# A change to a kernel

A Trainium2 kernel in raw Bass for eight cores. Each change is traced through the code before it is run; then its result is given, and at the end why.

## The inputs

The reference program's inputs, by name, type and shape, before any split over the cores:

~~~text
L0_attn_x: float32 [8, 2048, 1024]
L0_attn_fwd_a_logit: float32 [1024]
L0_attn_fwd_Wx: float32 [1024, 1024]
L0_attn_fwd_bx: float32 [1024]
L0_attn_fwd_Wgx: float32 [1024, 1024]
L0_attn_fwd_bgx: float32 [1024]
L0_attn_fwd_Wga: float32 [1024, 1024]
L0_attn_fwd_bga: float32 [1024]
L0_attn_fwd_Wo: float32 [1024, 1024]
L0_attn_fwd_bo: float32 [1024]
L0_attn_bwd_a_logit: float32 [1024]
L0_attn_bwd_Wx: float32 [1024, 1024]
L0_attn_bwd_bx: float32 [1024]
L0_attn_bwd_Wgx: float32 [1024, 1024]
L0_attn_bwd_bgx: float32 [1024]
L0_attn_bwd_Wga: float32 [1024, 1024]
L0_attn_bwd_bga: float32 [1024]
L0_attn_bwd_Wo: float32 [1024, 1024]
L0_attn_bwd_bo: float32 [1024]
L0_attn_ld_W: float32 [1024, 1024]
L0_attn_ld_b: float32 [1024]
L0_ffn_weights: float32 [1024, 1024]
L0_ffn_scale: float32 [1024]
L0_ffn_bias: float32 [1024]
~~~

## The kernel

This version passes the check below. Lines that stand in the diff are not repeated here, as marked.

~~~python
import numpy as np
import concourse.bass as bass
import concourse.mybir as mybir
from concourse.bass_utils import run_bass_kernel_spmd
F32 = mybir.dt.float32
BF16 = mybir.dt.bfloat16
AF = mybir.ActivationFunctionType
ALU = mybir.AluOpType
D = 1024
# ... lines 10 to 105 stand in the diff
    s_gelu = sem("s_gelu")
    s_p2 = sem("s_p2")
    s_xb = sem("s_xb")
    s_gx = sem("s_gx")
    s_ga = sem("s_ga")
    s_sig = sem("s_sig")
    s_a = sem("s_a")
    s_asq = sem("s_asq")
    s_t = sem("s_t")
# ... lines 115 to 188 stand in the diff
        for oc in range(CH):
            e.wait_ge(d_wx[oc], 16)
            e.dma_start(A4.ap()[:, 8192 + oc * 1024: 8192 + (oc + 1) * 1024], slab("Wxb", oc)
                        ).then_inc(d_wx[8 + oc], 16)
        for n in range(16):
            o = n % CH
            names = ("Wgxf", "Wgaf") if n < 8 else ("Wgxb", "Wgab")
            if n >= 2:
                e.wait_ge(s_gx, n - 1)
            e.dma_start(slab_ap[n % 2], slab(names[0], o)).then_inc(d_slab[n % 2], 16)
# ... lines 199 to 230 stand in the diff
            e.wait_ge(d_wx[n], 16)
            for k in range(CH):
# ... lines 233 to 239 stand in the diff
        for n in range(16):
            xb = A2 if n < CH else A3
            for g in range(2):
                if n == 0:
                    e.wait_ge(s_xb, 15 + g)
                else:
                    e.wait_ge(s_sig, 2 * (n - 1) + g + 1)
# ... lines 247 to 384 stand in the diff
        for i in range(2 * CH):
            c, hh = i // 2, i % 2
            e.wait_ge(d_xp[i % 8], 16 * (i // 8 + 1))
# ... lines 388 to 523 stand in the diff
        e.wait_ge(s_dvec, 1)
        e.tensor_scalar_mul(dvec_sb[:, 16:24], dvec_sb[:, 16:24], 0.5).then_inc(s_dvec, 1)
# ... lines 526 to 531 stand in the diff
            e.wait_ge(s_sig, 2 * n + 2)
            if n >= 2:
                e.wait_ge(s_scan, n - 1)
            e.tensor_single_scalar(ab_ap[p], ga_ap[p], dvec_sb[:, 8 * d + o: 8 * d + o + 1], ALU.mult
                                   ).then_inc(s_a, 1)
            e.tensor_mul(gx_ap[p], gx_ap[p], (A2 if d == 0 else A3).ap()[:, o * 2048:(o + 1) * 2048]
                         ).then_inc(s_gxx, 1)
            e.wait_ge(s_gxx, n + 1)
            e.wait_ge(s_t, n + 1)
            e.tensor_mul(gx_ap[p], gx_ap[p], tb_ap[p]).then_inc(s_xin, 1)
            e.wait_ge(s_xin, n + 1)
            hv = (A1 if d == 0 else A2).ap()[:, o * 2048:(o + 1) * 2048]
            if d == 0:
                e.tensor_tensor_scan(hv, ab_ap[p], gx_ap[p], 0.0, ALU.mult, ALU.add).then_inc(s_scan, 1)
# ... lines 546 to 655 stand in the diff
            tensor_program(e)
        @block.vector
        def _(e):
            vector_program(e)
        @block.scalar
        def _(e):
            scalar_program(e)
        @block.sync
        def _(e):
            sync_program(e)
        @block.gpsimd
        def _(e):
            gpsimd_program(e)
    nc.finalize()
    return nc
_NC_CACHE = {}
def _blocked(w):
    return np.ascontiguousarray(
        w.reshape(8, 128, 8, 128).transpose(1, 2, 0, 3).reshape(128, 8192))
def kernel(L0_attn_x, L0_attn_fwd_a_logit, L0_attn_fwd_Wx, L0_attn_fwd_bx,
           L0_attn_fwd_Wgx, L0_attn_fwd_bgx, L0_attn_fwd_Wga, L0_attn_fwd_bga,
           L0_attn_fwd_Wo, L0_attn_fwd_bo, L0_attn_bwd_a_logit, L0_attn_bwd_Wx,
           L0_attn_bwd_bx, L0_attn_bwd_Wgx, L0_attn_bwd_bgx, L0_attn_bwd_Wga,
           L0_attn_bwd_bga, L0_attn_bwd_Wo, L0_attn_bwd_bo, L0_attn_ld_W,
           L0_attn_ld_b, L0_ffn_weights, L0_ffn_scale, L0_ffn_bias):
    x = np.asarray(L0_attn_x, dtype=np.float32)
    assert x.shape == (B, S, D)
    if "nc" not in _NC_CACHE:
        _NC_CACHE["nc"] = build_program()
    nc = _NC_CACHE["nc"]
    wmap = {
        "Wxf": _blocked(np.asarray(L0_attn_fwd_Wx, np.float32)),
        "Wxb": _blocked(np.asarray(L0_attn_bwd_Wx, np.float32)),
        "Wgxf": _blocked(np.asarray(L0_attn_fwd_Wgx, np.float32)),
        "Wgxb": _blocked(np.asarray(L0_attn_bwd_Wgx, np.float32)),
        "Wgaf": _blocked(np.asarray(L0_attn_fwd_Wga, np.float32)),
        "Wgab": _blocked(np.asarray(L0_attn_bwd_Wga, np.float32)),
        "Wof": _blocked(np.asarray(L0_attn_fwd_Wo, np.float32)),
        "Wob": _blocked(np.asarray(L0_attn_bwd_Wo, np.float32)),
        "Wld": _blocked(np.asarray(L0_attn_ld_W, np.float32)),
        "Wffn": _blocked(np.ascontiguousarray(np.asarray(L0_ffn_weights, np.float32).T)),
    }
    vecs = np.zeros((128, 8 * len(VEC_NAMES)), np.float32)
    vv = {
        "af": L0_attn_fwd_a_logit, "ab": L0_attn_bwd_a_logit,
        "bxf": L0_attn_fwd_bx, "bxb": L0_attn_bwd_bx,
        "bgxf": L0_attn_fwd_bgx, "bgxb": L0_attn_bwd_bgx,
        "bgaf": L0_attn_fwd_bga, "bgab": L0_attn_bwd_bga,
        "bof": L0_attn_fwd_bo, "bob": L0_attn_bwd_bo,
        "ldb": L0_attn_ld_b, "fsc": L0_ffn_scale, "fbi": L0_ffn_bias,
    }
    for nm, v in vv.items():
# ... lines 708 to 718 stand in the diff
~~~

## The check

Each version is built for the chip and then run in the instruction-level simulator with its race detector on. The run must end, and the outputs must be finite and agree with the reference within bounds. A version can fail by a data race, a semaphore race, a deadlock, NaN or inf, wrong values, a read of memory that it has not written, or a refusal by the build. The simulator fills memory that was never written with NaN and refuses most reads of bytes that still belong to an earlier tile. The race detector takes semaphore waits and drains, with what follows from them, as order. Queue order serves between TensorE's matmuls and transposes, except in the row-tile case below; on another engine it does not order a compute instruction's write after an earlier compute instruction's read, whatever the distance. It also counts as data races, when nothing orders them, two engines on one PSUM bank and 32-partition quadrant, reads included; two matmuls from different row tiles of one tiling mode into one bank and quadrant; and two Pool instructions in which different Q7 cores both read or both write the same 16 partitions, the cores being counted from each operand's start partition. A wait on an engine's compute instruction covers its earlier compute instructions. Most reads of SBUF or PSUM bytes last written under another tensor's name are refused, padding included.

## Change 1, to the kernel above

~~~diff
--- before.py
+++ after.py
@@ -10,96 +10,92 @@
 S = 2048
 B = 8
 CH = 8
-HF = S // 2
 NT = 4
 EPS = 1e-5
 VEC_NAMES = ["af", "ab", "bxf", "bxb", "bgxf", "bgxb", "bgaf", "bgab",
              "bof", "bob", "ldb", "fsc", "fbi"]
 VCOL = {n: i * 8 for i, n in enumerate(VEC_NAMES)}
 W_NAMES = ["Wxf", "Wxb", "Wgxf", "Wgxb", "Wgaf", "Wgab", "Wof", "Wob", "Wld", "Wffn"]
+TAIL = [("WO", 0), ("LD", 0), ("WO", 1), ("FF", 0), ("LD", 1), ("WO", 2),
+        ("FF", 1), ("LD", 2), ("WO", 3), ("LD", 3), ("FF", 2), ("FF", 3)]
+NORMS = [st for st in TAIL if st[0] != "WO"]
+LN_OF = {st: i for i, st in enumerate(NORMS)}
 def build_program():
     nc = bass.Bass("TRN2", target_bir_lowering=False)
-    x_hbm = nc.dram_tensor("x", [D, S], F32, kind="ExternalInput")
+    x_hbm = nc.dram_tensor("x", [128, 4 * 4096], F32, kind="ExternalInput")
     w_hbm = {}
     for wn in W_NAMES:
         w_hbm[wn] = nc.dram_tensor(wn, [128, CH * D], F32, kind="ExternalInput")
     vecs_hbm = nc.dram_tensor("vecs", [128, 8 * len(VEC_NAMES)], F32, kind="ExternalInput")
-    out_hbm = nc.dram_tensor("out", [D, S], F32, kind="ExternalOutput")
+    out_hbm = nc.dram_tensor("out", [128, 4 * 4096], F32, kind="ExternalOutput")
     A1 = nc.alloc_sbuf_tensor("A1", [128, 16384], BF16)
     A2 = nc.alloc_sbuf_tensor("A2", [128, 16384], BF16)
     A3 = nc.alloc_sbuf_tensor("A3", [128, 16384], BF16)
     A4 = nc.alloc_sbuf_tensor("A4", [128, 16384], BF16)
-    A5 = nc.alloc_sbuf_tensor("A5", [128, 26624], BF16)
+    A5 = nc.alloc_sbuf_tensor("A5", [128, 16384], BF16)
+    SL = nc.alloc_sbuf_tensor("SL", [128, 4096], BF16)
+    WO = nc.alloc_sbuf_tensor("WO", [128, 16384], BF16)
+    sq_sb = nc.alloc_sbuf_tensor("sq_sb", [128, 3 * 512], BF16)
+    c_sb = nc.alloc_sbuf_tensor("c_sb", [128, 2 * 512], F32)
     vecs_sb = nc.alloc_sbuf_tensor("vecs_sb", [128, 8 * len(VEC_NAMES)], F32)
     dvec_sb = nc.alloc_sbuf_tensor("dvec_sb", [128, 48], F32)
-    ones_sb = nc.alloc_sbuf_tensor("ones_sb", [128, 1], BF16)
-    onesf_sb = nc.alloc_sbuf_tensor("onesf_sb", [1, 128], F32)
-    onesb_sb = nc.alloc_sbuf_tensor("onesb_sb", [1, 128], BF16)
-    srbf = nc.alloc_sbuf_tensor("srbf", [1, 4096], BF16)
-    srows = nc.alloc_sbuf_tensor("srows", [1, 4112], F32)
-    psA = nc.alloc_psum_tensor("psA", [128, 2048], F32)
-    psB = nc.alloc_psum_tensor("psB", [128, 2048], F32)
-    ps_half = [psA, psB]
+    ones_sb = nc.alloc_sbuf_tensor("ones_sb", [128, 128], BF16)
+    ps = nc.alloc_psum_tensor("ps", [128, 4096], F32)
     def f32v(arena, byte_off, n):
         return arena.ap()[:, byte_off // 2: byte_off // 2 + 2 * n].bitcast(F32)
-    R1, R2, R3, R4, R5, R6 = 0, 16384, 24576, 32768, 36864, 45056
     def vcol(nm, o):
         return vecs_sb[:, VCOL[nm] + o: VCOL[nm] + o + 1]
-    def ps_ap(slot, lo, hi):
-        base = (slot % 2) * 1024
-        return ps_half[slot // 2].ap()[:, base + lo: base + hi]
-    def bc_ap(slot):
-        return bass.AP(ps_half[slot // 2], (slot % 2) * 1024, [[2048, 128], [0, 2], [1, 1024]])
+    def bank(b, n=1):
+        return ps.ap()[:, b * 512:(b + n) * 512]
+    def bank_twice(b):
+        return bass.AP(ps, b * 512, [[4096, 128], [0, 2], [1, 512]])
     def wtile(base_ap, o, k):
         return base_ap[:, o * 1024 + k * 128: o * 1024 + (k + 1) * 128]
     def slab(wn, o):
         return w_hbm[wn].ap()[:, o * 1024:(o + 1) * 1024]
-    eps_ap = srows.ap()[0:1, 4096:4097]
-    xp_ap = ([f32v(A5, R1 + 4096 * i, 1024) for i in range(4)] +
-             [f32v(A5, R3, 1024), f32v(A5, R3 + 4096, 1024),
-              f32v(A5, R5, 1024), f32v(A5, R5 + 4096, 1024)])
-    A4f = A4.ap().bitcast(F32)
-    gx_ap = [A4f[:, 0:2048], f32v(A5, R1, 2048)]
-    ga_ap = [A4f[:, 2048:4096], f32v(A5, R1 + 8192, 2048)]
-    ab_ap = [A4f[:, 4096:6144], f32v(A5, R3, 2048)]
-    tb_ap = [A4f[:, 6144:8192], f32v(A5, R5, 2048)]
-    slab_ap = [A5.ap()[:, 8192 + i * 1024: 8192 + (i + 1) * 1024] for i in range(4)]
-    wob_ap = slab_ap
-    wof_ap = [A5.ap()[:, R6 // 2 + i * 1024: R6 // 2 + (i + 1) * 1024] for i in range(4)]
-    wt_ap = [f32v(A5, R6, 1024), f32v(A5, R6 + 4096, 1024)]
-    xc_ap = [f32v(A5, R1 + 4096 * i, 1024) for i in range(4)]
-    u_ap = [f32v(A5, R3, 1024), f32v(A5, R3 + 4096, 1024)]
-    rsq_ap = [A5.ap()[:, R4 // 2: R4 // 2 + 1024], A5.ap()[:, R4 // 2 + 1024: R4 // 2 + 2048]]
-    x1bf = A2.ap()
-    rsq6_ap = [x1bf[:, 8192 + k * 1024: 8192 + (k + 1) * 1024] for k in range(CH)]
-    rsq8_ap = [A4.ap()[:, k * 1024:(k + 1) * 1024] for k in range(CH)]
-    r2bf_ap = [A5.ap()[:, R1 // 2 + k * 1024: R1 // 2 + (k + 1) * 1024] for k in range(CH)]
-    r2f = [A3.ap().bitcast(F32), A1.ap().bitcast(F32)]
-    out_ap = [f32v(A5, R5, 1024), f32v(A5, R5 + 4096, 1024)]
-    out3 = f32v(A5, R5, 2048).rearrange("p (c t) -> p c t", c=2)
-    ln2u3 = f32v(A5, R6, 2048).rearrange("p (c t) -> p c t", c=2)
-    srow = [srows.ap()[0:1, i * 1024:(i + 1) * 1024] for i in range(4)]
-    hi_ap = [srbf.ap()[0:1, 0:1024], srbf.ap()[0:1, 2048:3072]]
-    lo_ap = [srbf.ap()[0:1, 1024:2048], srbf.ap()[0:1, 3072:4096]]
-    albe_ap = [f32v(A5, R2, 1024), f32v(A5, R2 + 4096, 1024)]
-    def albe_bc(i):
-        return albe_ap[i].unsqueeze(1).to_broadcast((128, 2, 1024))
-    def r1view(h):
-        return A1.ap()[:, h * 8192:(h + 1) * 8192]
-    def x1view(h):
-        return A2.ap()[:, h * 8192:(h + 1) * 8192]
+    def pair(ap2):
+        return ap2.rearrange("p (c t) -> p c t", c=2)
+    eps_ap = dvec_sb[:, 40:41]
+    xp_ap = [f32v(A5, 4096 * i, 1024) for i in range(8)]
+    gx_ap = [f32v(A4, 0, 2048), f32v(A5, 0, 2048)]
+    ga_ap = [f32v(A4, 8192, 2048), f32v(A5, 8192, 2048)]
+    ab_ap = [f32v(A4, 16384, 2048), f32v(A5, 16384, 2048)]
+    tb_ap = [f32v(A4, 24576, 2048), f32v(A5, 24576, 2048)]
+    slab_ap = [SL.ap()[:, i * 1024:(i + 1) * 1024] for i in range(4)]
+    wt_ap = [f32v(SL, 0, 1024), f32v(SL, 4096, 1024)]
+    wof, wob = WO.ap()[:, 0:8192], WO.ap()[:, 8192:16384]
+    wld, wsg = A3.ap()[:, 0:8192], A3.ap()[:, 8192:16384]
+    def xq(q, k, n=1):
+        return f32v(A4, (q % 2) * 16384 + k * 2048, 512 * n)
+    def g2(k):
+        return A5.ap()[:, k * 512:(k + 1) * 512]
+    def r1(q, k, n=1):
+        base = A5.ap()[:, 4096:8192] if q < 3 else A2.ap()[:, 0:4096]
+        return base[:, k * 512:(k + n) * 512]
+    def r2(q, k, n=1):
+        return f32v(A5, 16384 + k * 2048, 512 * n) if q < 3 else f32v(A1, k * 2048, 512 * n)
+    def sq1(i):
+        return sq_sb.ap()[:, (i % 3) * 512:(i % 3 + 1) * 512]
+    def sq2(i):
+        return SL.ap()[:, (i % 4) * 512:(i % 4 + 1) * 512]
+    def r2b(i):
+        return SL.ap()[:, 2048 + (i % 4) * 512: 2048 + (i % 4 + 1) * 512]
+    def cv(ln):
+        return c_sb.ap()[:, (ln % 2) * 512:(ln % 2 + 1) * 512]
+    def cv_twice(ln):
+        return cv(ln).unsqueeze(1).to_broadcast((128, 2, 512))
+    def mean_bank(st):
+        return 4 if st[0] == "LD" or st == NORMS[-1] else 6
     sem = nc.alloc_semaphore
     d_vecs = sem("d_vecs")
     d_xp = [sem(f"d_xp{i}") for i in range(8)]
     d_wx = [sem(f"d_wx{i}") for i in range(16)]
     d_slab = [sem(f"d_slab{i}") for i in range(4)]
-    d_wof = [sem(f"d_wof{i}") for i in range(4)]
-    d_wob = [sem(f"d_wob{i}") for i in range(4)]
+    d_wo = [sem(f"d_wo{i}") for i in range(16)]
     d_wld = [sem(f"d_wld{i}") for i in range(8)]
     d_wt = [sem(f"d_wt{i}") for i in range(2)]
-    d_xc = [sem(f"d_xc{i}") for i in range(4)]
-    d_out = [sem(f"d_out{i}") for i in range(2)]
-    d_last = [sem(f"d_last{i}") for i in range(8)]
+    d_xq = [sem(f"d_xq{i}") for i in range(4)]
+    d_out = [sem(f"d_out{i}") for i in range(4)]
     s_const = sem("s_const")
     s_ae = sem("s_ae")
     s_dvec = sem("s_dvec")
@@ -115,74 +111,67 @@
     s_gxx = sem("s_gxx")
     s_xin = sem("s_xin")
     s_scan = sem("s_scan")
-    s_wof = sem("s_wof")
-    s_wob = sem("s_wob")
+    s_sgn = sem("s_sgn")
+    s_wo = sem("s_wo")
     s_u = sem("s_u")
     s_g2 = sem("s_g2")
+    s_xx = sem("s_xx")
     s_ld = sem("s_ld")
-    s_xx = sem("s_xx")
     s_r1 = sem("s_r1")
-    s_sq = sem("s_sq")
+    s_sq1 = sem("s_sq1")
     s_st = sem("s_st")
-    s_sgn = sem("s_sgn")
     s_msq = sem("s_msq")
-    s_nmean = sem("s_nmean")
     s_var = sem("s_var")
     s_lnv = sem("s_lnv")
     s_rstd = sem("s_rstd")
-    s_hi = sem("s_hi")
-    s_lo = sem("s_lo")
-    s_bc = sem("s_bc")
-    s_albe = sem("s_albe")
-    s_be = sem("s_be")
-    s_ap = sem("s_ap")
+    s_d1 = sem("s_d1")
     s_x1 = sem("s_x1")
     s_ff = sem("s_ff")
     s_rl = sem("s_rl")
-    s_rl2 = sem("s_rl2")
     s_r2 = sem("s_r2")
     s_r2b = sem("s_r2b")
+    s_sq2 = sem("s_sq2")
+    s_d2 = sem("s_d2")
     s_o = sem("s_o")
+    def store(e, q, pk):
+        e.wait_ge(s_o, 4 * q + pk + 1)
+        e.dma_start(out_hbm.ap()[:, q * 4096 + pk * 1024: q * 4096 + (pk + 1) * 1024], r2(q, 2 * pk, 2)
+                    ).then_inc(d_out[pk], 16)
     def sync_program(e):
         e.dma_start(vecs_sb[:], vecs_hbm.ap()).then_inc(d_vecs, 16)
         for i in range(0, 2 * CH, 2):
-            c, hh = i // 2, i % 2
             if i >= 8:
                 e.wait_ge(s_gelu, i - 7)
-            e.dma_start(xp_ap[i % 8], x_hbm.ap()[c * 128:(c + 1) * 128, hh * 1024:(hh + 1) * 1024]
-                        ).then_inc(d_xp[i % 8], 16)
-        for n in range(2 * CH):
-            o, h = n % CH, n // CH
-            if n < 3:
-                e.wait_ge(s_scan, 16)
-            else:
-                e.wait_ge(s_u, max(n - 3, 1))
-            e.dma_start(xc_ap[n % 4], x_hbm.ap()[o * 128:(o + 1) * 128, h * HF:(h + 1) * HF]
-                        ).then_inc(d_xc[n % 4], 16)
-        for n in range(2 * CH):
-            o, h = n % CH, n // CH
-            if n < 4:
-                e.wait_ge(s_u, 13 + n)
-            else:
-                e.wait_ge(s_xx, n - 3)
-            e.dma_start(xc_ap[n % 4], x_hbm.ap()[o * 128:(o + 1) * 128, h * HF:(h + 1) * HF]
-                        ).then_inc(d_xc[n % 4], 16)
-            oc = n - 3
-            if 0 <= oc < CH:
+            load_xp(e, i)
+        e.wait_ge(s_scan, 15)
+        for q in range(2):
+            load_xq(e, q)
+            for oc in range(4 * q, 4 * q + 4):
                 if oc < 2:
-                    e.wait_ge(s_wof, 14 + 2 * oc)
+                    e.wait_ge(s_gx, 16)
+                    e.wait_ge(s_ga, 16)
                 else:
                     e.wait_ge(s_sgn, oc - 1)
                 e.dma_start(wt_ap[oc % 2], slab("Wffn", oc)).then_inc(d_wt[oc % 2], 16)
+        e.wait_ge(s_r1, 8)
+        load_xq(e, 2)
         for pk in range(4):
-            e.wait_ge(s_o, pk + 1)
-            k = 2 * pk
-            e.dma_start(out_hbm.ap()[k * 128:(k + 1) * 128, 0:HF], out_ap[0]).then_inc(d_out[0], 16)
-        for pk in range(4):
-            e.wait_ge(s_o, 4 + pk + 1)
-            k = 2 * pk + 1
-            e.dma_start(out_hbm.ap()[k * 128:(k + 1) * 128, HF:S],
-                        r2f[0][:, k * 1024:(k + 1) * 1024]).then_inc(d_last[k], 16)
+            store(e, 0, pk)
+        e.wait_ge(s_r1, 16)
+        load_xq(e, 3)
+        for q in range(1, 3):
+            for pk in range(4):
+                store(e, q, pk)
+        for pk in range(0, 4, 2):
+            store(e, 3, pk)
+    def load_xp(e, i):
+        c, hh = i // 2, i % 2
+        src = x_hbm.ap().rearrange("p (q k t) -> p q k t", q=4, k=8)[:, 2 * hh:2 * hh + 2, c, :]
+        e.dma_start(xp_ap[i % 8].rearrange("p (q t) -> p q t", q=2), src).then_inc(d_xp[i % 8], 16)
+    def load_xq(e, q):
+        for a in range(2):
+            e.dma_start(xq(q, 4 * a, 4), x_hbm.ap()[:, q * 4096 + a * 2048: q * 4096 + (a + 1) * 2048]
+                        ).then_inc(d_xq[2 * (q % 2) + a], 16)
     def gpsimd_program(e):
         for oc in range(CH):
             e.dma_start(A4.ap()[:, oc * 1024:(oc + 1) * 1024], slab("Wxf", oc)).then_inc(d_wx[oc], 16)
@@ -199,32 +188,22 @@
             if n >= 2:
                 e.wait_ge(s_ga, n - 1)
             e.dma_start(slab_ap[2 + n % 2], slab(names[1], o)).then_inc(d_slab[2 + n % 2], 16)
-        for m in range(4):
-            q = m % 2
-            for j in range(4):
-                if m > 0:
-                    e.wait_ge(s_wof, 4 * (m - 1) + j + 1)
-                e.dma_start(wof_ap[j], slab("Wof", q * 4 + j)).then_inc(d_wof[j], 16)
-            for j in range(4):
-                if m == 0:
-                    e.wait_ge(s_gx if j < 2 else s_ga, 15 + j % 2)
-                else:
-                    e.wait_ge(s_wob, 4 * (m - 1) + j + 1)
-                e.dma_start(wob_ap[j], slab("Wob", q * 4 + j)).then_inc(d_wob[j], 16)
-            if m < 2:
-                for j in range(4):
-                    oc = m * 4 + j
-                    if oc == 0:
-                        e.wait_ge(s_scan, 15)
-                    e.dma_start(A4.ap()[:, oc * 1024:(oc + 1) * 1024], slab("Wld", oc)).then_inc(d_wld[oc], 16)
-        for pk in range(4):
-            e.wait_ge(s_o, pk + 1)
-            k = 2 * pk + 1
-            e.dma_start(out_hbm.ap()[k * 128:(k + 1) * 128, 0:HF], out_ap[1]).then_inc(d_out[1], 16)
+            e.dma_start(WO.ap()[:, n * 1024:(n + 1) * 1024], slab("Wof" if n < 8 else "Wob", o)
+                        ).then_inc(d_wo[n], 16)
+        e.wait_ge(s_ga, 16)
+        e.wait_ge(s_gxx, 16)
+        for oc in range(CH):
+            e.dma_start(wtile_slab(wld, oc), slab("Wld", oc)).then_inc(d_wld[oc], 16)
+        for q in range(4):
+            for k in range(CH):
+                e.wait_ge(s_u, 8 * q + k + 1)
+                e.tensor_scalar(xq(q, k), xq(q, k), 2.0, vcol("ldb", k), ALU.mult, ALU.add).then_inc(s_xx, 1)
+    def wtile_slab(base, oc):
+        return base[:, oc * 1024:(oc + 1) * 1024]
     def tensor_program(e):
         for n in range(16):
             d, o = n // CH, n % CH
-            ps = ps_half[n % 2]
+            b0 = 4 * (n % 2)
             wv = A4.ap()[:, 8192 * d: 8192 * (d + 1)]
             if n >= 2:
                 e.wait_ge(s_xb, n - 1)
@@ -233,7 +212,7 @@
                 for t in range(NT):
                     if n == 0 and t % 2 == 0:
                         e.wait_ge(s_gelu, 2 * k + t // 2 + 1)
-                    mm = e.matmul(ps.ap()[:, t * 512:(t + 1) * 512], wtile(wv, o, k),
+                    mm = e.matmul(bank(b0 + t), wtile(wv, o, k),
                                   A1.ap()[:, k * 2048 + t * 512: k * 2048 + (t + 1) * 512],
                                   start=k == 0, stop=k == CH - 1)
             mm.then_inc(s_p2, 1)
@@ -247,138 +226,89 @@
                 e.wait_ge(d_slab[2 * g + n % 2], 16 * (n // 2 + 1))
                 for k in range(CH):
                     for t in range(NT):
-                        mm = e.matmul(ps_half[g].ap()[:, t * 512:(t + 1) * 512],
-                                      slab_ap[2 * g + n % 2][:, k * 128:(k + 1) * 128],
+                        mm = e.matmul(bank(4 * g + t), slab_ap[2 * g + n % 2][:, k * 128:(k + 1) * 128],
                                       xb.ap()[:, k * 2048 + t * 512: k * 2048 + (t + 1) * 512],
                                       start=k == 0, stop=k == CH - 1)
                 mm.then_inc(s_ga if g else s_gx, 1)
+        def stats(st, o):
+            ln, q = LN_OF[st], st[1]
+            if o == 0 and ln >= 2:
+                prev = [s for s in NORMS[:ln] if mean_bank(s) == mean_bank(st)][-1]
+                e.wait_ge(s_d1 if prev[0] == "LD" else s_d2, 4 * (prev[1] + 1))
+            mb = mean_bank(st)
+            if st[0] == "LD":
+                e.wait_ge(s_r1, 8 * q + o + 1)
+                e.matmul(bank(mb), ones_sb.ap(), r1(q, o), start=o == 0, stop=o == CH - 1)
+                e.wait_ge(s_sq1, 8 * q + o + 1)
+                e.matmul(bank(mb + 1), ones_sb.ap(), sq1(8 * q + o), start=o == 0, stop=o == CH - 1
+                         ).then_inc(s_st, 1)
+            else:
+                e.wait_ge(s_r2b, 8 * q + o + 1)
+                e.matmul(bank(mb), ones_sb.ap(), r2b(8 * q + o), start=o == 0, stop=o == CH - 1)
+                e.wait_ge(s_sq2, 8 * q + o + 1)
+                e.matmul(bank(mb + 1), ones_sb.ap(), sq2(8 * q + o), start=o == 0, stop=o == CH - 1
+                         ).then_inc(s_st, 1)
+        def hcol(arena, q, k):
+            return arena.ap()[:, k * 2048 + q * 512: k * 2048 + (q + 1) * 512]
+        def bank_free(i, o):
+            st, po = (TAIL[i], o - 4) if o >= 4 else (TAIL[i - 1], o + 4)
+            done = {"WO": s_g2, "LD": s_r1, "FF": s_rl}[st[0]]
+            e.wait_ge(done, 8 * st[1] + po + 1)
         e.wait_ge(s_scan, 8)
-        for m in range(4):
-            h, q = m // 2, m % 2
-            for j in range(4):
-                if m == 0:
-                    e.wait_ge(s_sig, 31 + j // 2)
+        for o in range(CH):
+            e.wait_ge(s_sig, 31 + o // 4)
+            e.wait_ge(d_wo[o], 16)
+            for k in range(CH):
+                e.matmul(bank(o), wtile(wof, o, k), hcol(A1, 0, k), start=k == 0, stop=False)
+        for o in range(CH):
+            e.wait_ge(d_wo[8 + o], 16)
+            for k in range(CH):
+                if o == 0:
+                    e.wait_ge(s_scan, 8 + k + 1)
+                mm = e.matmul(bank(o), wtile(wob, o, k), hcol(A2, 0, k), start=False, stop=k == CH - 1)
+            mm.then_inc(s_wo, 1)
+        e.wait_ge(s_const, 1)
+        for i in range(1, len(TAIL)):
+            st = TAIL[i]
+            kind, q = st
+            before = TAIL[i - 1]
+            for o in range(CH):
+                if i == 1 and o < 4:
+                    e.wait_ge(s_g2, o + 5)
                 else:
-                    e.wait_ge(s_u, 4 * (m - 1) + j + 1)
-                e.wait_ge(d_wof[j], 16 * (m + 1))
-                for k in range(CH):
-                    for t in range(2):
-                        mm = e.matmul(ps_ap(j, t * 512, (t + 1) * 512), wof_ap[j][:, k * 128:(k + 1) * 128],
-                                      A1.ap()[:, k * 2048 + h * HF + t * 512: k * 2048 + h * HF + (t + 1) * 512],
-                                      start=k == 0, stop=False)
-                mm.then_inc(s_wof, 1)
-            for j in range(4):
-                e.wait_ge(d_wob[j], 16 * (m + 1))
-                for k in range(CH):
-                    if m == 0 and j == 0:
-                        e.wait_ge(s_scan, 8 + k + 1)
-                    for t in range(2):
-                        mm = e.matmul(ps_ap(j, t * 512, (t + 1) * 512), wob_ap[j][:, k * 128:(k + 1) * 128],
-                                      A2.ap()[:, k * 2048 + h * HF + t * 512: k * 2048 + h * HF + (t + 1) * 512],
-                                      start=False, stop=k == CH - 1)
-                mm.then_inc(s_wob, 1)
-        def sums(src, slot, k, sem_inc):
-            for t in range(2):
-                mm = e.matmul(ps_ap(slot, t * 512, (t + 1) * 512)[0:1, :], ones_sb.ap()[:],
-                              src[:, t * 512:(t + 1) * 512], start=k == 0, stop=k == CH - 1)
-            if sem_inc:
-                mm.then_inc(s_st, 1)
-        def ld_block(n):
-            h, o = n // CH, n % CH
-            if n < 2:
-                e.wait_ge(s_u, 13 + n)
-            else:
-                e.wait_ge(s_r1, n - 1)
-            if h == 0:
-                e.wait_ge(d_wld[o], 16)
-            if o == 0:
-                e.wait_ge(s_g2, 8 * (h + 1))
-            for k in range(CH):
-                for t in range(2):
-                    mm = e.matmul(ps_ap(o % 2, t * 512, (t + 1) * 512), wtile(A4.ap()[:, 0:8192], o, k),
-                                  A3.ap()[:, k * 2048 + h * HF + t * 512: k * 2048 + h * HF + (t + 1) * 512],
-                                  start=k == 0, stop=k == CH - 1)
-            mm.then_inc(s_ld, 1)
-        def stats1(h, o):
-            if o == 0 and h == 0:
-                e.wait_ge(s_const, 4)
-                e.wait_ge(s_u, 16)
-            if o == 0 and h == 1:
-                e.wait_ge(s_albe, 2)
-            e.wait_ge(s_r1, h * CH + o + 1)
-            sums(r1view(h)[:, o * 1024:(o + 1) * 1024], 2, o, False)
-            e.wait_ge(s_sq, h * CH + o + 1)
-            sums(rsq_ap[o % 2] if h == 0 else rsq6_ap[o], 3, o, True)
-        def bcast(t, i):
-            e.wait_ge(s_hi, 2 * t + i + 1)
-            for c in range(2):
-                e.matmul(ps_ap(2 + i, c * 512, (c + 1) * 512), onesb_sb.ap()[:],
-                         hi_ap[i][:, c * 512:(c + 1) * 512], start=True, stop=False)
-            e.wait_ge(s_lo, 2 * t + i + 1)
-            for c in range(2):
-                mm = e.matmul(ps_ap(2 + i, c * 512, (c + 1) * 512), onesb_sb.ap()[:],
-                              lo_ap[i][:, c * 512:(c + 1) * 512], start=False, stop=True)
-            mm.then_inc(s_bc, 1)
-        def bcast32(r, slot):
-            for c in range(2):
-                mm = e.matmul(ps_ap(slot, c * 512, (c + 1) * 512), onesf_sb.ap()[:],
-                              srow[r][:, c * 512:(c + 1) * 512], start=True, stop=True)
-            mm.then_inc(s_bc, 1)
-        for o in range(CH):
-            ld_block(o)
-            if o >= 2:
-                stats1(0, o - 2)
-        stats1(0, 6)
-        stats1(0, 7)
-        for o in range(CH):
-            ld_block(8 + o)
-            if o == 1:
-                bcast(0, 0)
-            if o == 2:
-                bcast(0, 1)
-            if o >= 4:
-                stats1(1, 2 * (o - 4))
-                stats1(1, 2 * (o - 4) + 1)
-        for h in range(2):
-            for o in range(CH):
-                n = h * CH + o
-                if n < 2:
-                    e.wait_ge(s_r1, 15 + n)
-                    e.wait_ge(s_sgn, 8)
+                    bank_free(i, o)
+                if kind == "WO":
+                    for k in range(CH):
+                        e.matmul(bank(o % 4), wtile(wof, o, k), hcol(A1, q, k), start=k == 0, stop=False)
+                    for k in range(CH):
+                        mm = e.matmul(bank(o % 4), wtile(wob, o, k), hcol(A2, q, k), start=False,
+                                      stop=k == CH - 1)
+                    mm.then_inc(s_wo, 1)
+                elif kind == "LD":
+                    if q == 0:
+                        e.wait_ge(d_wld[o], 16)
+                    for k in range(CH):
+                        if o == 0:
+                            e.wait_ge(s_g2, 8 * q + k + 1)
+                        mm = e.matmul(bank(o % 4), wtile(wld, o, k), g2(k), start=k == 0, stop=k == CH - 1)
+                    mm.then_inc(s_ld, 1)
                 else:
-                    e.wait_ge(s_rl, n - 1)
-                for k in range(CH):
-                    if o == 0 and k % 2 == 0:
-                        e.wait_ge(s_x1, 4 * h + k // 2 + 1)
-                    for t in range(2):
-                        mm = e.matmul(ps_ap(o % 2, t * 512, (t + 1) * 512), wtile(A4.ap()[:, 8192:16384], o, k),
-                                      x1view(h)[:, k * 1024 + t * 512: k * 1024 + (t + 1) * 512],
-                                      start=k == 0, stop=k == CH - 1)
-                mm.then_inc(s_ff, 1)
-                if o == 0:
-                    bcast(1 + h, 0)
-                    bcast(1 + h, 1)
-                if o >= 6:
-                    if o == 6:
-                        e.wait_ge(s_albe, 2 * (h + 2))
-                    e.wait_ge(s_r2b, h * CH + o - 6 + 1)
-                    sums(r2bf_ap[o - 6], 2, o - 6, False)
-            for k in range(2, CH):
-                e.wait_ge(s_r2b, h * CH + k + 1)
-                sums(r2bf_ap[k], 2, k, False)
-            for k in range(CH):
-                e.wait_ge(s_sq, 16 + h * CH + k + 1)
-                sums(rsq8_ap[k], 3, k, True)
-        e.wait_ge(s_rstd, 4)
-        bcast32(3, 2)
-        e.wait_ge(s_be, 4)
-        bcast32(2, 3)
+                    if q == 0:
+                        e.wait_ge(s_sgn, o + 1)
+                    for k in range(CH):
+                        if o == 0 and k % 2 == 0:
+                            e.wait_ge(s_x1, 4 * q + k // 2 + 1)
+                        mm = e.matmul(bank(o % 4), wtile(wsg, o, k), r1(q, k), start=k == 0, stop=k == CH - 1)
+                    mm.then_inc(s_ff, 1)
+                if o < 2 and before[0] != "WO":
+                    stats(before, 6 + o)
+                if o >= 2 and kind != "WO":
+                    stats(st, o - 2)
+        stats(TAIL[-1], 6)
+        stats(TAIL[-1], 7)
     def scalar_program(e):
-        for i in range(1, 2 * CH, 2):
-            if i < 8:
-                c, hh = i // 2, i % 2
-                e.dma_start(xp_ap[i], x_hbm.ap()[c * 128:(c + 1) * 128, hh * 1024:(hh + 1) * 1024]
-                            ).then_inc(d_xp[i], 16)
+        for i in range(1, CH, 2):
+            load_xp(e, i)
         e.wait_ge(d_vecs, 16)
         e.activation(dvec_sb[:, 0:8], vecs_sb[:, VCOL["af"]:VCOL["af"] + 8], AF.Sigmoid).then_inc(s_ae, 1)
         e.activation(dvec_sb[:, 8:16], vecs_sb[:, VCOL["ab"]:VCOL["ab"] + 8], AF.Sigmoid).then_inc(s_ae, 1)
@@ -388,136 +318,91 @@
             e.activation(A1.ap()[:, c * 2048 + hh * 1024: c * 2048 + (hh + 1) * 1024],
                          xp_ap[i % 8], AF.Gelu_apprx_tanh).then_inc(s_gelu, 1)
             if i + 8 < 2 * CH and i % 2 == 1:
-                j = i + 8
                 e.wait_ge(s_gelu, i + 1)
-                e.dma_start(xp_ap[j % 8], x_hbm.ap()[(j // 2) * 128:(j // 2 + 1) * 128, 1024:2048]
-                            ).then_inc(d_xp[j % 8], 16)
+                load_xp(e, i + 8)
         for n in range(16):
             o = n % CH
             e.wait_ge(s_p2, n + 1)
-            e.activation((A2 if n < CH else A3).ap()[:, o * 2048:(o + 1) * 2048], ps_half[n % 2].ap()[:],
+            e.activation((A2 if n < CH else A3).ap()[:, o * 2048:(o + 1) * 2048], bank(4 * (n % 2), 4),
                          AF.Identity, bias=vcol("bxf" if n < CH else "bxb", o)).then_inc(s_xb, 1)
         for n in range(16):
             o, p = n % CH, n % 2
             e.wait_ge(s_gx, n + 1)
             if n >= 2:
                 e.wait_ge(s_scan, n - 1)
-            e.activation(gx_ap[p], psA.ap()[:], AF.Sigmoid, bias=vcol("bgxf" if n < CH else "bgxb", o)
+            e.activation(gx_ap[p], bank(0, 4), AF.Sigmoid, bias=vcol("bgxf" if n < CH else "bgxb", o)
                          ).then_inc(s_sig, 1)
             e.wait_ge(s_ga, n + 1)
-            e.activation(ga_ap[p], psB.ap()[:], AF.Sigmoid, bias=vcol("bgaf" if n < CH else "bgab", o)
+            e.activation(ga_ap[p], bank(4, 4), AF.Sigmoid, bias=vcol("bgaf" if n < CH else "bgab", o)
                          ).then_inc(s_sig, 1)
             e.wait_ge(s_a, n + 1)
             e.activation(tb_ap[p], ab_ap[p], AF.Square).then_inc(s_asq, 1)
             e.wait_ge(s_asq, n + 1)
             e.activation(tb_ap[p], tb_ap[p], AF.Sqrt, bias=1.0, scale=-1.0).then_inc(s_t, 1)
-        for n in range(16):
-            o, h = n % CH, n // CH
-            e.wait_ge(s_u, n + 1)
-            e.activation(A3.ap()[:, o * 2048 + h * HF: o * 2048 + (h + 1) * HF], u_ap[n % 2],
-                         AF.Gelu_apprx_tanh, bias=dvec_sb[:, 16 + o:17 + o]).then_inc(s_g2, 1)
-        def twice_x(n):
-            if n < 2:
-                e.wait_ge(s_g2, 15 + n)
-            else:
-                e.wait_ge(s_r1, n - 1)
-            e.wait_ge(d_xc[n % 4], 16 * (4 + n // 4 + 1))
-            e.activation(u_ap[n % 2], xc_ap[n % 4], AF.Copy, scale=2.0).then_inc(s_xx, 1)
-        def moments(t):
-            s1ps = ps_ap(2, 0, 1024)[0:1, :]
-            e.wait_ge(s_st, 8 * (t + 1))
-            if t > 0:
-                e.wait_ge(s_lo, 2 * t)
-            e.activation(srow[2], s1ps, AF.Square, scale=1.0 / float(np.sqrt(D))).then_inc(s_msq, 1)
-            e.activation(srow[0], s1ps, AF.Identity, scale=-1.0 / D).then_inc(s_nmean, 1)
-        def log_var(t):
-            e.wait_ge(s_var, t + 1)
-            e.activation(srow[1], srow[2], AF.Ln, bias=eps_ap, scale=1.0 / D).then_inc(s_lnv, 1)
-        def rstd(t):
-            e.wait_ge(s_lnv, t + 1)
-            e.activation(srow[3], srow[1], AF.Exp, scale=-0.5).then_inc(s_rstd, 1)
-        def high(t, i):
-            if t > 0:
-                e.wait_ge(s_bc, 2 * t)
-            if i == 0:
-                e.wait_ge(s_rstd, t + 1)
-            else:
-                e.wait_ge(s_be, t + 1)
-            e.activation(hi_ap[i], srow[3 if i == 0 else 2], AF.Identity).then_inc(s_hi, 1)
-        def spread(t, i):
-            if t == 2:
-                e.wait_ge(s_x1, 8)
-            e.wait_ge(s_bc, 2 * t + i + 1)
-            e.activation(albe_ap[i], ps_ap(2 + i, 0, 1024), AF.Identity).then_inc(s_albe, 1)
-        def chain(t):
-            moments(t)
-            log_var(t)
-            rstd(t)
-            high(t, 0)
-            spread(t, 0)
-            high(t, 1)
-            spread(t, 1)
-        def square1(h, o):
-            e.wait_ge(s_r1, h * CH + o + 1)
-            if h == 0 and o >= 2:
-                e.wait_ge(s_st, o - 1)
-            e.activation(rsq_ap[o % 2] if h == 0 else rsq6_ap[o], r1view(h)[:, o * 1024:(o + 1) * 1024],
-                         AF.Square).then_inc(s_sq, 1)
-        for o in range(CH):
-            twice_x(o)
-            square1(0, o)
-        moments(0)
-        log_var(0)
-        twice_x(8)
-        rstd(0)
-        high(0, 0)
-        e.wait_ge(s_wob, 16)
-        spread(0, 0)
-        twice_x(9)
-        high(0, 1)
-        spread(0, 1)
-        twice_x(10)
-        square1(1, 0)
-        for o in range(3, CH):
-            twice_x(8 + o)
-            square1(1, o - 2)
-        square1(1, 6)
-        square1(1, 7)
-        for h in range(2):
-            chain(1 + h)
+        def gelu_u(q, o):
+            e.wait_ge(s_u, 8 * q + o + 1)
+            e.activation(g2(o), bank(o if q == 0 else o % 4), AF.Gelu_apprx_tanh, bias=dvec_sb[:, 16 + o:17 + o]
+                         ).then_inc(s_g2, 1)
+        def square1(q, o):
+            i = 8 * q + o
+            e.wait_ge(s_r1, i + 1)
+            if i >= 3:
+                j = i - 3
+                e.wait_ge(s_st, 8 * LN_OF[("LD", j // 8)] + j % 8 + 1)
+            e.activation(sq1(i), r1(q, o), AF.Square).then_inc(s_sq1, 1)
+        def relu(q, o):
+            e.wait_ge(s_ff, 8 * q + o + 1)
+            if 1 <= q < 3 and o % 2 == 0:
+                e.wait_ge(d_out[o // 2], 16 * q)
+            e.activation(r2(q, o), bank(o % 4), AF.Relu, bias=dvec_sb[:, 32 + o:33 + o],
+                         scale=dvec_sb[:, 24 + o:25 + o]).then_inc(s_rl, 1)
+        def square2(q, o):
+            i = 8 * q + o
+            e.wait_ge(s_r2, i + 1)
+            if i >= 4:
+                j = i - 4
+                e.wait_ge(s_st, 8 * LN_OF[("FF", j // 8)] + j % 8 + 1)
+            e.activation(sq2(i), r2(q, o), AF.Square, bias=dvec_sb[:, 41:42]).then_inc(s_sq2, 1)
+        def mean_squared(st):
+            ln = LN_OF[st]
+            e.wait_ge(s_st, 8 * ln + 8)
+            if ln >= 2:
+                prev = NORMS[ln - 2]
+                e.wait_ge(s_x1 if prev[0] == "LD" else s_o, 4 * prev[1] + 4)
+            e.activation(cv(ln), bank(mean_bank(st)), AF.Square).then_inc(s_msq, 1)
+        def rstd(st):
+            ln = LN_OF[st]
+            e.wait_ge(s_var, ln + 1)
+            e.activation(cv(ln), cv(ln), AF.Ln).then_inc(s_lnv, 1)
+            e.wait_ge(s_lnv, ln + 1)
+            e.activation(cv(ln), cv(ln), AF.Exp, scale=-0.5).then_inc(s_rstd, 1)
+        for i, st in enumerate(TAIL):
+            kind, q = st
+            before = TAIL[i - 1]
             for o in range(CH):
-                n = h * CH + o
-                e.wait_ge(s_ff, n + 1)
-                if n < 2:
-                    e.wait_ge(s_r1, 15 + n)
+                if kind == "WO":
+                    gelu_u(q, o)
+                elif kind == "LD":
+                    square1(q, o)
                 else:
-                    e.wait_ge(s_r2, n - 1)
-                e.activation(u_ap[o % 2], ps_ap(o % 2, 0, 1024), AF.Relu, bias=dvec_sb[:, 32 + o:33 + o],
-                             scale=dvec_sb[:, 24 + o:25 + o]).then_inc(s_rl, 1)
-                e.wait_ge(s_rl, n + 1)
-                e.activation(u_ap[o % 2], u_ap[o % 2], AF.Relu, bias=dvec_sb[:, 40:41], scale=-1.0
-                             ).then_inc(s_rl2, 1)
-                for k in ([o - 2] if 2 <= o < 7 else [5, 6, 7] if o == 7 else []):
-                    e.wait_ge(s_r2b, h * CH + k + 1)
-                    e.activation(rsq8_ap[k], r2bf_ap[k], AF.Square).then_inc(s_sq, 1)
-        moments(3)
-        log_var(3)
-        rstd(3)
+                    relu(q, o)
+                    if o > 0:
+                        square2(q, o - 1)
+                if o == 1 and i > 0 and before[0] != "WO":
+                    mean_squared(before)
+                if o == 2 and i > 0 and before[0] != "WO":
+                    rstd(before)
+            if kind == "FF":
+                square2(q, 7)
+        mean_squared(TAIL[-1])
+        rstd(TAIL[-1])
+        for pk in range(1, 4, 2):
+            store(e, 3, pk)
         for pk in range(4):
-            e.wait_ge(s_o, 4 + pk + 1)
-            k = 2 * pk
-            e.dma_start(out_hbm.ap()[k * 128:(k + 1) * 128, HF:S],
-                        r2f[0][:, k * 1024:(k + 1) * 1024]).then_inc(d_last[k], 16)
-        for i in range(2):
-            e.wait_ge(d_out[i], 64)
-        for k in range(CH):
-            e.wait_ge(d_last[k], 16)
+            e.wait_ge(d_out[pk], 64)
     def vector_program(e):
-        e.memset(eps_ap, EPS)
-        e.memset(ones_sb[:], 1.0).then_inc(s_const, 1)
-        e.memset(onesf_sb[:], 1.0).then_inc(s_const, 1)
-        e.memset(onesb_sb[:], 1.0).then_inc(s_const, 1)
-        e.memset(dvec_sb[:, 40:41], 200.0).then_inc(s_const, 1)
+        e.memset(ones_sb[:], 1.0 / D).then_inc(s_const, 1)
+        e.memset(dvec_sb[:, 41:42], -100.0).then_inc(s_const, 1)
         e.wait_ge(d_vecs, 16)
         e.tensor_add(dvec_sb[:, 16:24], vecs_sb[:, VCOL["bof"]:VCOL["bof"] + 8],
                      vecs_sb[:, VCOL["bob"]:VCOL["bob"] + 8]).then_inc(s_dvec, 1)
@@ -526,6 +411,7 @@
         e.tensor_scalar_mul(dvec_sb[:, 24:32], vecs_sb[:, VCOL["fsc"]:VCOL["fsc"] + 8], 2.0).then_inc(s_dvec, 1)
         e.tensor_scalar_add(dvec_sb[:, 32:40], vecs_sb[:, VCOL["fbi"]:VCOL["fbi"] + 8], 100.0).then_inc(s_dvec, 1)
         e.wait_ge(s_dvec, 4)
+        e.wait_ge(s_const, 2)
         e.wait_ge(s_ae, 2)
         for n in range(16):
             d, o, p = n // CH, n % CH, n % 2
@@ -546,110 +432,83 @@
             else:
                 e.tensor_tensor_scan(hv[:, ::-1], ab_ap[p][:, ::-1], gx_ap[p][:, ::-1], 0.0,
                                      ALU.mult, ALU.add).then_inc(s_scan, 1)
-        e.wait_ge(s_scan, 16)
-        for n in range(16):
-            e.wait_ge(s_wob, n + 1)
-            e.wait_ge(d_xc[n % 4], 16 * (n // 4 + 1))
-            if n >= 2:
-                e.wait_ge(s_g2, n - 1)
-            e.scalar_tensor_tensor(u_ap[n % 2], ps_ap(n % 4, 0, 1024), 0.5, xc_ap[n % 4], ALU.mult, ALU.add
-                                   ).then_inc(s_u, 1)
-        def res1(n):
-            h, o = n // CH, n % CH
-            e.wait_ge(s_ld, n + 1)
-            e.wait_ge(s_xx, n + 1)
-            e.scalar_tensor_tensor(r1view(h)[:, o * 1024:(o + 1) * 1024], ps_ap(o % 2, 0, 1024),
-                                   vcol("ldb", o), u_ap[o % 2], ALU.add, ALU.add).then_inc(s_r1, 1)
-        def variance(t):
-            e.wait_ge(s_msq, t + 1)
-            e.tensor_sub(srow[2], ps_ap(3, 0, 1024)[0:1, :], srow[2]).then_inc(s_var, 1)
-        def low(t, i):
-            e.wait_ge(s_hi, 2 * t + i + 1)
-            e.tensor_sub(lo_ap[i], srow[3 if i == 0 else 2], hi_ap[i]).then_inc(s_lo, 1)
-        def shift(t):
-            e.wait_ge(s_rstd, t + 1)
-            e.wait_ge(s_var, t + 1)
-            e.tensor_mul(srow[2], srow[0], srow[3]).then_inc(s_be, 1)
-        def low_shift(t):
-            e.wait_ge(s_be, t + 1)
-            low(t, 1)
-        def apply1(h, pk):
-            lo, hi = h * 8192 + pk * 2048, h * 8192 + (pk + 1) * 2048
-            r1v = A1.ap()[:, lo:hi].rearrange("p (c t) -> p c t", c=2)
-            x1v = A2.ap()[:, lo:hi].rearrange("p (c t) -> p c t", c=2)
-            e.wait_ge(s_albe, 2 * h + 1)
-            if pk == 0:
-                e.wait_ge(s_r1, 8 * (h + 1))
-            e.tensor_tensor(x1v, r1v, albe_bc(0), ALU.mult).then_inc(s_ap, 1)
-            e.wait_ge(s_ap, 4 * h + pk + 1)
-            e.wait_ge(s_albe, 2 * h + 2)
-            e.tensor_tensor(x1v, x1v, albe_bc(1), ALU.add).then_inc(s_x1, 1)
-        def apply2(pk):
-            e.wait_ge(s_albe, 5)
-            if pk > 0:
-                e.wait_ge(s_o, pk)
-            r2v = r2f[0][:, pk * 2048:(pk + 1) * 2048].rearrange("p (c t) -> p c t", c=2)
-            e.tensor_tensor(ln2u3, r2v, albe_bc(0), ALU.mult).then_inc(s_ap, 1)
-            e.wait_ge(s_ap, 8 + pk + 1)
-            e.wait_ge(s_albe, 6)
-            if pk > 0:
-                e.wait_ge(d_out[0], 16 * pk)
-                e.wait_ge(d_out[1], 16 * pk)
-            e.tensor_tensor(out3, ln2u3, albe_bc(1), ALU.add).then_inc(s_o, 1)
-        for o in range(CH):
-            e.wait_ge(d_wt[o % 2], 16 * (o // 2 + 1))
-            e.tensor_scalar(A4.ap()[:, 8192 + o * 1024: 8192 + (o + 1) * 1024], wt_ap[o % 2], 0.0, 0.5,
-                            ALU.is_ge, ALU.subtract).then_inc(s_sgn, 1)
-            res1(o)
-        variance(0)
-        res1(8)
-        low(0, 0)
-        shift(0)
-        res1(9)
-        low_shift(0)
-        apply1(0, 0)
-        res1(10)
-        apply1(0, 1)
-        apply1(0, 2)
-        res1(11)
-        apply1(0, 3)
-        for n in range(12, 16):
-            res1(n)
-        for h in range(2):
-            variance(1 + h)
-            low(1 + h, 0)
-            shift(1 + h)
-            low_shift(1 + h)
+        def mix(q, o):
+            e.wait_ge(s_wo, 8 * q + o + 1)
+            if o % 4 == 0:
+                e.wait_ge(d_xq[2 * (q % 2) + o // 4], 16 * (q // 2 + 1))
+            b = bank(o if q == 0 else o % 4)
+            e.scalar_tensor_tensor(b, b, 0.5, xq(q, o), ALU.mult, ALU.add).then_inc(s_u, 1)
+        def sign(oc):
+            e.wait_ge(d_wt[oc % 2], 16 * (oc // 2 + 1))
+            e.tensor_scalar(wtile_slab(wsg, oc), wt_ap[oc % 2], 0.0, 0.5, ALU.is_ge, ALU.subtract
+                            ).then_inc(s_sgn, 1)
+        def res1(q, o):
+            e.wait_ge(s_ld, 8 * q + o + 1)
+            e.wait_ge(s_xx, 8 * q + o + 1)
+            e.tensor_tensor(r1(q, o), bank(o % 4), xq(q, o), ALU.add).then_inc(s_r1, 1)
+        def res2(q, o):
+            i = 8 * q + o
+            e.wait_ge(s_rl, i + 1)
+            e.scalar_tensor_tensor(r2(q, o), r2(q, o), 200.0, r1(q, o), ALU.min, ALU.add).then_inc(s_r2, 1)
+            e.wait_ge(s_r2, i + 1)
+            if i >= 4:
+                j = i - 4
+                e.wait_ge(s_st, 8 * LN_OF[("FF", j // 8)] + j % 8 + 1)
+            e.tensor_scalar_add(r2b(i), r2(q, o), -100.0).then_inc(s_r2b, 1)
+        def variance(st):
+            ln = LN_OF[st]
+            e.wait_ge(s_msq, ln + 1)
+            e.scalar_tensor_tensor(cv(ln), bank(mean_bank(st) + 1), EPS, cv(ln), ALU.add, ALU.subtract
+                                   ).then_inc(s_var, 1)
+        def centre(st, pk):
+            kind, q = st
+            if kind == "LD":
+                e.wait_ge(s_st, 8 * LN_OF[st] + 8)
+                v = pair(r1(q, 2 * pk, 2))
+                e.tensor_tensor(v, v, bank_twice(mean_bank(st)), ALU.subtract).then_inc(s_d1, 1)
+            else:
+                e.wait_ge(s_sq2, 8 * q + 8)
+                v = pair(r2(q, 2 * pk, 2))
+                e.scalar_tensor_tensor(v, v, -100.0, bank_twice(mean_bank(st)), ALU.add, ALU.subtract).then_inc(s_d2, 1)
+        def scale(st, pk):
+            kind, q = st
+            ln = LN_OF[st]
+            e.wait_ge(s_rstd, ln + 1)
+            if kind == "LD":
+                e.wait_ge(s_d1, 4 * q + pk + 1)
+                v = pair(r1(q, 2 * pk, 2))
+                e.tensor_tensor(v, v, cv_twice(ln), ALU.mult).then_inc(s_x1, 1)
+            else:
+                e.wait_ge(s_d2, 4 * q + pk + 1)
+                v = pair(r2(q, 2 * pk, 2))
+                e.tensor_tensor(v, v, cv_twice(ln), ALU.mult).then_inc(s_o, 1)
+        def norm_step(st, j):
+            if j == 0:
+                variance(st)
+            elif j == 1:
+                centre(st, 0)
+                centre(st, 1)
+            elif j == 2:
+                centre(st, 2)
+                centre(st, 3)
+            elif j <= 6:
+                scale(st, j - 3)
+        for i, st in enumerate(TAIL):
+            kind, q = st
+            before = TAIL[i - 1] if i > 0 else ("WO", 0)
             for o in range(CH):
-                n = h * CH + o
-                if o % 2 == 0:
-                    if h == 0:
-                        apply1(1, o // 2)
-                    else:
-                        apply2(o // 2)
-                e.wait_ge(s_rl2, n + 1)
-                if n == 8:
-                    e.wait_ge(s_x1, 8)
-                e.scalar_tensor_tensor(r2f[h][:, o * 1024:(o + 1) * 1024], u_ap[o % 2], -1.0,
-                                       x1view(h)[:, o * 1024:(o + 1) * 1024], ALU.mult, ALU.add
-                                       ).then_inc(s_r2, 1)
-                e.wait_ge(s_r2, n + 1)
-                if n == 0:
-                    e.wait_ge(s_xx, 16)
-                if n == 8:
-                    e.wait_ge(s_st, 24)
-                e.tensor_copy(r2bf_ap[o], r2f[h][:, o * 1024:(o + 1) * 1024]).then_inc(s_r2b, 1)
-        variance(3)
-        shift(3)
-        for pk in range(4):
-            dst = r2f[0][:, pk * 2048:(pk + 1) * 2048].rearrange("p (c t) -> p c t", c=2)
-            r2v = r2f[1][:, pk * 2048:(pk + 1) * 2048].rearrange("p (c t) -> p c t", c=2)
-            e.wait_ge(s_bc, 7)
-            e.wait_ge(s_o, 4)
-            e.tensor_tensor(dst, r2v, bc_ap(2), ALU.mult).then_inc(s_ap, 1)
-            e.wait_ge(s_ap, 12 + pk + 1)
-            e.wait_ge(s_bc, 8)
-            e.tensor_tensor(dst, dst, bc_ap(3), ALU.add).then_inc(s_o, 1)
+                if kind == "WO":
+                    mix(q, o)
+                    if q == 0:
+                        sign(o)
+                elif kind == "LD":
+                    res1(q, o)
+                else:
+                    res2(q, o)
+                if o >= 1 and before[0] != "WO":
+                    norm_step(before, o - 1)
+        for j in range(7):
+            norm_step(TAIL[-1], j)
     with nc.Block() as block:
         @block.tensor
         def _(e):
@@ -708,11 +567,12 @@
         vecs[:, VCOL[nm]:VCOL[nm] + 8] = np.asarray(v, np.float32).reshape(8, 128).T
     in_maps = []
     for b in range(B):
-        m = {"x": np.ascontiguousarray(x[b].T), "vecs": vecs}
+        m = {"x": np.ascontiguousarray(x[b].reshape(4, 512, 8, 128).transpose(3, 0, 2, 1).reshape(128, 16384)),
+             "vecs": vecs}
         m.update(wmap)
         in_maps.append(m)
     res = run_bass_kernel_spmd(nc, in_maps, core_ids=list(range(B)))
     out = np.empty((B, S, D), np.float32)
     for b in range(B):
-        out[b] = np.asarray(res.results[b]["out"]).T
+        out[b] = np.asarray(res.results[b]["out"]).reshape(128, 4, 8, 512).transpose(1, 3, 2, 0).reshape(S, D)
     return out
~~~

### Trace

1. Diff in order:
   - Constants: `HF` goes; `TAIL`, `NORMS`, `LN_OF` arrive.
   - `x` and `out` become [128, 16384].
   - SBUF: A5 shrinks; `SL`, `WO`, `sq_sb`, `c_sb` are added; `ones_sb` widens to 128 columns. PSUM becomes one `ps` of 8 banks.
   - Views `xq`, `g2`, `r1`, `r2`, `sq1`, `sq2`, `r2b`, `cv`; semaphores renamed.
   - Sync: `load_xp`, `load_xq`, `wt` loads, `store`.
   - Pool: `WO` and `Wld` loads, then `tensor_scalar` on `xq`.
   - Tensor: WO/LD/FF stages over banks 0-3, statistics in banks 4-7.
   - Scalar and Vector: a normalisation spread over the following stage.
   - Host: new packing.

2. Does SBUF fit? A1 to A5 take 5 × 32768 = 163840 bytes, `SL` 8192, `WO` 32768, `sq_sb` 3072, `c_sb` 4096, `vecs_sb` 416, `dvec_sb` 192, `ones_sb` 256: 212832. The Trainium skill on SBUF gives about 208 KiB usable, 212992 bytes. The margin is at most 160 bytes, and every size is a multiple of 32. It fits on the printed lines; any small builder constants would share those 160 bytes. PSUM is exactly 16 KiB.

3. Host layout: `reshape(4,512,8,128).transpose(3,0,2,1)` gives [p, q, k, t]. `load_xp` takes two q at one c, 1024 times in order. `load_xq` half a covers k = 4a..4a+3, columns `q*4096 + a*2048`. The output inverse restores (q, t, k, p). Consistent.

4. Front-phase buffers. `xp_ap` has eight 4096-byte slots filling A5. Slot 0 is reloaded at i = 8 after `s_gelu` 1; odd i+8 waits `s_gelu` i+1. Slabs now have SL to themselves and reuse waits `s_gx`/`s_ga` n-1. All of `WO` is written once, with one semaphore per slab.

5. `load_xq(0)` covers A4 bytes 0-16383 (`gx_ap[0]`, `ga_ap[0]`) and `load_xq(1)` covers `ab_ap[0]`, `tb_ap[0]`. Only `s_scan` 15 is awaited: is n = 15 still there? p = n % 2 puts n = 15 in A5; n = 14 is the last user and its scan is number 15. Closed. q = 2 waits `s_r1` 8, q = 3 `s_r1` 16: the last readers of each slot, with Pool's rewrite covered by `s_xx`.

6. `Wld` enters A3[0:8192] after `s_ga` 16 and `s_gxx` 16, covering matmul and Vector readers of A3. The sign weights go to A3's upper half behind `mix(0,0)`, hence behind `s_wo` and the gate matmuls. `wt` shares SL with slabs: `s_gx` 16 and `s_ga` 16 for oc < 2, then `s_sgn` oc-1. The later `sq2` and `r2b` in SL follow `s_ff`, whose matmuls waited `s_sgn` up to 8.

7. WO 0 uses all banks: o < 4 after `s_sig` 31, o >= 4 after 32. Each accumulation group has its bank, so opening eight groups is harmless by the PSUM page's zero-region rule. Weights `wof` then `wob` accumulate; A2 columns wait `s_scan` 9..16.

8. Bank reuse: LD 0 o = 0 waits `s_g2` 5, and its k loop raises that to 8, so banks 4-5 are free before `stats`. Later, `bank_free` for o < 4 takes the previous stage's o+4: LD 1 o = 0 waits `s_rl` 5, the last reader of bank 0. For o = 7 it takes the same stage's o = 3. `mix` rewrites its bank in place and `gelu_u` follows by `s_u`.

9. Statistics banks. NORMS order is LD0, FF0, LD1, FF1, LD2, LD3, FF2, FF3, and `stats` issue in that order, so `8*ln + o + 1` counts correctly. LD uses banks 4-5, FF 6-7, FF3 4-5. LD3 finds prev LD2 and waits `s_d1` 12; FF3 finds LD3 and waits `s_d1` 16; FF2 waits `s_d2` 8. Could Scalar's `mean_squared` read the mean bank while `centre` does? `variance` waits `s_msq` ln+1 ahead of `centre` on Vector, so no.

10. `cv` alternates: ln = 5 (LD3) waits NORMS[3] = FF1, `s_o` 8; ln = 7 waits LD3, `s_x1` 16. Ln waits `s_var`, Exp `s_lnv`, scaling `s_rstd`.

11. g2 is single: `gelu_u(1,0)` waits `s_u` 9, from `s_wo` 9, behind the LD 0 matmuls. r1 is shared by q 0-2: `res1(1,0)` writes after Vector's `res2(0,0)` read it; `res2` waits its own `s_r2`, and `s_ld` 9 follows the FF 0 matmuls. r1(3) exists beside r1(2) for the order LD3, FF2, so it lies in A2, written after `s_ld` 25, behind WO 3. r2(3) in A1 likewise.

12. In-place normalising: `centre` for LD waits `s_st` full, covering `square1` and the mean matmuls. For FF, `s_sq2` 8q+8 plus `variance` covers Square and the r2b reads. `scale` waits `s_d1`/`s_d2`. r2 reuse at q = 1 and 2 waits `d_out` 16 and 32; the odd o follows the even one.

13. Rings: `square1` at i = 8 waits `s_st` 6; FF2's first `res2` (i = 16, j = 12) waits 29. In FF q, `res2(q,4)` waits stats o = 0, issued at tensor o = 2. No circle.

14. Deadlock across stages, LD 1: tensor o = 0, `stats(FF0,6)`, o = 1, `stats(FF0,7)`; Scalar's `mean_squared` follows `square1(1,1)`; Vector's variance follows `res1(1,1)`. Each supplier comes earlier. Sync: store 0 needs `s_o` 4, made during LD 1, before `s_r1` 16 is needed, and `load_xq(3)` serves WO 3. The last stores are split between Sync and Scalar; Scalar waits 64 on each `d_out`.

15. Values: `min(relu, 200) + x1`, with -100 in `r2b`, Square and `centre`, equals the clipped form. `2x + ldb` moves to Pool, which touches only SBUF. `ones_sb` = 1/1024 is exact in bf16; EPS enters `variance`. Each Vector op has at most one PSUM tensor input. `eps_ap` names unwritten column 40 but nothing printed reads it; column 41 is set before `s_r2`.

16. Forecast: no step leads to a failure. The riskiest new access is `centre` reading a mean bank Scalar also reads, closed by `e.wait_ge(s_msq, ln + 1)`. The thin SBUF margin of at most 160 bytes is the main remaining doubt.

Verdict before the run: it passes the check (chance of passing: 83 in 100).

### Result

The version passed the check. It also gave the right result on a Trainium2 chip.

## Why change 1 passed

A near version deadlocked:

~~~text
DeadlockException: Deadlock detected!
simulate(): machine quiescent with 5 timeline(s) still parked — deadlock:
  Core 0: DVE waits for ACT, ACT waits for PE, PE waits for DVE.
  Core 0: DVE is stuck at I-3772 (EventSemaphore, just before kernel.py:452): s_rl (Sem194) is 27 and must be >= 28. ACT I-4399 (Activation, kernel.py:357) would add 1, but comes 1 instruction after I-4398, where ACT is stuck; 4 more instructions would add to it.
[cut]
~~~

From that version to this one:

~~~diff
--- before.py
+++ after.py
@@ -86,5 +86,5 @@
         return cv(ln).unsqueeze(1).to_broadcast((128, 2, 512))
     def mean_bank(st):
-        return 4 if st[0] == "LD" else 6
+        return 4 if st[0] == "LD" or st == NORMS[-1] else 6
     sem = nc.alloc_semaphore
     d_vecs = sem("d_vecs")
@@ -234,6 +234,6 @@
             ln, q = LN_OF[st], st[1]
             if o == 0 and ln >= 2:
-                prev = [s for s in NORMS[:ln] if s[0] == st[0]][-1]
-                e.wait_ge(s_d1 if st[0] == "LD" else s_d2, 4 * (prev[1] + 1))
+                prev = [s for s in NORMS[:ln] if mean_bank(s) == mean_bank(st)][-1]
+                e.wait_ge(s_d1 if prev[0] == "LD" else s_d2, 4 * (prev[1] + 1))
             mb = mean_bank(st)
             if st[0] == "LD":
@@ -466,9 +466,9 @@
                 e.wait_ge(s_st, 8 * LN_OF[st] + 8)
                 v = pair(r1(q, 2 * pk, 2))
-                e.tensor_tensor(v, v, bank_twice(4), ALU.subtract).then_inc(s_d1, 1)
+                e.tensor_tensor(v, v, bank_twice(mean_bank(st)), ALU.subtract).then_inc(s_d1, 1)
             else:
                 e.wait_ge(s_sq2, 8 * q + 8)
                 v = pair(r2(q, 2 * pk, 2))
-                e.scalar_tensor_tensor(v, v, -100.0, bank_twice(6), ALU.add, ALU.subtract).then_inc(s_d2, 1)
+                e.scalar_tensor_tensor(v, v, -100.0, bank_twice(mean_bank(st)), ALU.add, ALU.subtract).then_inc(s_d2, 1)
         def scale(st, pk):
             kind, q = st
~~~

The tightest place is `("FF", 3)`, which follows `("FF", 2)` directly. Tensor issues FF3's first `stats` after the matmuls of o = 2 and before those of o = 3.

In the near version that call waits for `s_d2` 12, the end of FF2's centring. Vector issues `centre(st, 3)` for FF2 only after `res2(3, 3)`, which needs `s_rl` 28. Relu 28 needs `s_ff` 28, the o = 3 matmuls held behind the same `stats`. The message shows this ring: DVE waits for ACT, ACT for PE, PE for DVE, with `s_rl` at 27 and 28 wanted. The Tensor wait itself is in the cut part, so its place is read from the code.

Here `or st == NORMS[-1]` sends FF3 to banks 4 and 5. Their previous user is LD3, so `stats` waits for `s_d1` 16, whose last four counts are made while FF2 runs. That wait also covers LD3's `mean_squared` and `variance` reads, since `variance` waits on `s_msq` and precedes `centre` on Vector. `centre` follows by `bank_twice(mean_bank(st))`.

The rule comes from code and message: queues issue in order, so a wait must not need something that depends on work behind it in its own queue.

The trace in hindsight. The forecast was right. Step 9 decided it: FF3 "finds LD3 and waits `s_d1` 16". It never set that wait against the FF3 loop, and step 14 walked only LD 1, so the place where the near version hung was closed in part.

Step 1: "WO/LD/FF stages over banks 0-3" is false for WO 0, which uses `bank(o)`, banks 0 to 7; step 7 corrects it.

Step 6: "whose matmuls waited `s_sgn` up to 8" is false for the first blocks: the matmuls of `s_ff` 1 wait on `s_sgn` only for 1. The first `r2b` and `sq2` writes are ordered after the sign reads by waits on `s_r2`, a later Vector instruction.

The result settles the 160-byte SBUF doubt of step 2.

To carry over. When one normalisation's statistics reuse PSUM banks in a software-pipelined tail, walk each adjacent pair of stages, including two of one kind in a row, and check that the bank-free wait needs nothing that depends on matmuls queued behind it.
